# A change to a kernel

A Trainium2 kernel in raw Bass. Each change is traced through the code before it is run; then its result is given, and at the end why.

## The inputs

From the reference program:

~~~python
kernel_name = 'mk_early_fusion_d1_tok_img768_r4_4321bd'
~~~

The reference program's inputs, by name, type and shape:

~~~text
x: float32 [4, 3, 64, 64]
txt: float32 [4, 128, 192]
L0_tok_conv_w: float32 [192, 3, 4, 4]
L0_tok_conv_b: float32 [192]
L0_tok_k_w: float32 [96, 192]
L0_tok_k_b: float32 [96]
L0_tok_v_w: float32 [96, 192]
L0_tok_v_b: float32 [96]
L0_tok_q_w: float32 [96, 192]
L0_tok_q_b: float32 [96]
L0_tok_proj_w: float32 [192, 96]
L0_tok_proj_b: float32 [192]
L0_attn_Wqkv: float32 [192, 576]
L0_attn_bqkv: float32 [576]
L0_attn_Wb1: float32 [192, 128]
L0_attn_Wb2: float32 [128, 60]
L0_attn_temperature: float32 [1]
L0_attn_Wproj: float32 [192, 192]
L0_attn_bproj: float32 [192]
L0_attn_ln_w: float32 [192]
L0_attn_ln_b: float32 [192]
L0_attn_mn_w: float32 [16]
L0_attn_mn_b: float32 [16]
L0_ffn_router_w: float32 [8, 192]
L0_ffn_w1: float32 [8, 512, 192]
L0_ffn_w2: float32 [8, 192, 512]
~~~

## The kernel

This version passes the check below. Parts that the changes do not touch are left out, as marked.

~~~python
from contextlib import ExitStack
from math import log, prod
import concourse.bass as bass
from concourse import mybir
ALU = mybir.AluOpType
ACT = mybir.ActivationFunctionType
F32 = mybir.dt.float32
F16 = mybir.dt.float16
I32 = mybir.dt.int32
U32 = mybir.dt.uint32
AX_X = mybir.AxisListType.X
P = 128
B = 4
NI = 256
D = 192
DC = D // 2
KD = 96
NP1 = 3 * 4 * 4 + 1
CT = 3
T = B * CT
IT = NI // P
H = 12
DH = D // H
SLOT = 4 * DH
HG = P // SLOT
G = H // HG
GB = G // 2
VS = 64.0
FS = 16.0
VE = DH + 1
R = 128
E = 8
FI = 512
MC = FI // P
NS = T * 2 + E - 1
NSP = NS + 1
LEAD = 7
STEP = 8
LAG = 2
assert (NS - LEAD) % STEP == 0
WIN = STEP + LAG
WINDOWS = [0] + list(range(LEAD - LAG, NS - LAG, STEP))
assert WIN * 3 < 32 and LEAD <= WIN
NTOK = T * P
WS = 256.0
W1H, W1L = 0, FI
W1BH, W1BL = 2 * FI, 3 * FI
W2H = 4 * FI
W2L = W2H + MC * D
XW = W2L + MC * D
STG = 2048
EPS = 1e-5
PI = 3.141592653589793
RSQRT_MAGIC = float(0x5F3759DF)
NO_TOKEN = 100000.0
def build(nc, A, x2_dram, y_dram, out):
    with ExitStack() as ctx:
        def sb(name, shape, dt=F32):
            return ctx.enter_context(nc.sbuf_tensor(name, shape, dt))
        def sem(name):
            return ctx.enter_context(nc.semaphore(name))
        bank = [ctx.enter_context(nc.psum_tensor(f"bank{i}", [P, 512], F32)) for i in range(8)]
# ... lines 63 to 93 left out
        ident16 = sb("ident16", [P, P], F16)
        causal = sb("causal", [P, P])
        before = sb("before", [P, P])
# ... lines 97 to 137 left out
        sh = sb("sh", [P, T])
        xT = sb("xT", [P, 2, 3, P], F16)
        qk = sb("qk", [P, T, 2 * H, 4, DH], F16)
        ga = sb("ga", [P, T, 2 * H])
        gb = sb("gb", [P, T, 2 * H])
# ... lines 143 to 145 left out
        v32 = sb("v32", [P, T * H, DH])
        vg = sb("vg", [P, T * H, 2, VE], F16)
        state = sb("state", [P, G * HG * VE])
        st_half = sb("st_half", [P, 2, 2, G * HG * VE], F16)
        rden = sb("rden", [P, 2, H])
        osum = sb("osum", [P, CT * H])
        oT = sb("oT", [DC + 1, CT, 2, P])
        xr = sb("xr", [P, 2 * CT, 2 * D], F16)
        wr = sb("wr", [DC, 2, E])
        lg = sb("lg", [P, T, E])
        wx = sb("wx", [P, E * XW], F16)
        by_expert = wx[:].rearrange("p (e c) -> p e c", c=XW)
        iota_e = sb("iota_e", [P, E])
        iota_p = sb("iota_p", [P, P])
        iota_p16 = sb("iota_p16", [P, P], F16)
        row1 = sb("row1", [P, 1])
        choice1 = sb("choice1", [P, 2 * T])
# ... lines 163 to 170 left out
        at = [0]
        def carve(words):
            at[0] += words
            return late[:, at[0] - words:at[0]]
        cola = carve(T * P).bitcast(F16).rearrange("p (n c) -> p n c", c=P)
        cole = carve(2 * T * NSP).rearrange("p (n c) -> p n c", c=NSP)
        colb = carve(2 * T * NSP).bitcast(F16).rearrange("p (n v c) -> p n v c", v=2, c=NSP)
        src = sb("src", [P, 4, NSP])
        dst_row = sb("dst_row", [P, NSP], U32)
        tok_row = sb("tok_row", [P, NSP], U32)
        expf = sb("expf", [1, NSP])
        pow8 = sb("pow8", [1, WIN])
        packf = sb("packf", [1, len(WINDOWS), WIN])
        packs = sb("packs", [1, len(WINDOWS), 2])
        packi = sb("packi", [1, len(WINDOWS), 2], I32)
        expert = sb("expert", [1, len(WINDOWS)], I32)
        imp = sb("imp", [P, E])
        gate = sb("gate", [P, 2, T])
        xg = carve(4 * D).bitcast(F16).rearrange("p (k c) -> p k c", k=4)
        xe = carve(3 * P).bitcast(F16).rearrange("p (k c) -> p k c", k=2)
        act32 = carve(2 * FI).rearrange("p (k c) -> p k c", k=2)
        acth = carve(FI).bitcast(F16).rearrange("p (k c) -> p k c", k=2)
        actl = carve(FI).bitcast(F16).rearrange("p (k c) -> p k c", k=2)
        ye = carve(4 * D).rearrange("p (k c) -> p k c", k=4)
        s_tok_loaded = sem("tok_loaded")
        s_img_loaded = sem("img_loaded")
        s_txt_loaded = sem("txt_loaded")
        s_attn_loaded = sem("attn_loaded")
        s_const_ready = sem("const_ready")
        s_pool_step = sem("pool_step")
        s_axt_mm = sem("axt_mm")
        s_axt_ready = sem("axt_ready")
        s_setup_mm = sem("setup_mm")
        s_mt_ready = sem("mt_ready")
        s_wv_ready = sem("wv_ready")
        s_lnb_mm = sem("lnb_mm")
        s_mnb_mm = sem("mnb_mm")
        s_wq_ready = sem("wq_ready")
        s_wp_ready = sem("wp_ready")
        s_step = sem("step")
        s_ones_ready = sem("ones_ready")
        s_g_mm = sem("g_mm")
        s_g_ready = sem("g_ready")
        s_vp_mm = sem("vp_mm")
        s_vp_ready = sem("vp_ready")
# ... lines 216 to 283 left out
        s_w_low = sem("w_low")
        s_iota_ready = sem("iota_ready")
        s_ls_ready = sem("ls_ready")
        s_ex_ready = sem("ex_ready")
        s_pb_ready = sem("pb_ready")
        s_sel_ready = sem("sel_ready")
        s_rank_mm = sem("rank_mm")
        s_imp_mm = sem("imp_mm")
        s_onehot_ready = sem("onehot_ready")
        s_src_mm = sem("src_mm")
        s_rows_ready = sem("rows_ready")
        s_expert_ready = sem("expert_ready")
        s_xg_clear = sem("xg_clear")
        s_gathered = [sem(f"gathered{i}") for i in range(4)]
        s_scattered = [sem(f"scattered{i}") for i in range(4)]
        s_xe_mm = sem("xe_mm")
        s_xe_ready = sem("xe_ready")
        s_up_mm = sem("up_mm")
        s_act_ready = sem("act_ready")
        s_high_ready = sem("high_ready")
        s_low_ready = sem("low_ready")
        s_down_mm = sem("down_mm")
        s_y_ready = sem("y_ready")
        s_y_loaded = [sem(f"y_loaded{i}") for i in range(4)]
        s_sum_ready = sem("sum_ready")
        s_out_done = sem("out_done")
        PT, XT = T - CT, T - 2 * CT
        misc = [("tr", 0), ("tr", 1)]
        for t in range(T + 1):
            misc += [("o", t - 4)] * (0 <= t - 4 < PT) + [("x", t - 7)] * (0 <= t - 7 < XT) + [("tr", t + 2)] * (t + 2 < T)
        use = {k: n for n, k in enumerate(misc)}
        parts = {"w1a": (FI, P, W1H, W1L), "w1b": (FI, D - P, W1BH, W1BL), "w2": (MC * D, P, W2H, W2L)}
        jobs = [(k, e0) for k in parts for e0 in range(0, E, STG // parts[k][0])]
        loads = [sum(2 if k == "w1b" else 1 for k, _ in jobs[n % 2:n + 1:2]) for n in range(len(jobs))]
        def staged(n, rows=P):
            kind, e0 = jobs[n]
            width, low_rows, high, low = parts[kind]
            ne = STG // width
            return (stage[0:rows, n % 2, 0:ne * width].rearrange("p (e c) -> p e c", c=width),
                    by_expert[0:rows, e0:e0 + ne, high:high + width], by_expert[0:rows, e0:e0 + ne, low:low + width])
        def twice(t, n):
            return eb[:, t % 2, n * D:(n + 1) * D].rearrange("p (h e) -> p h e", e=DH).unsqueeze(2).broadcast_to([P, H, 2, DH])
        def half_of(t, n, low):
            heads = qk[:, t, n * H:(n + 1) * H]
            if n == 0:
                return heads[:, :, 2 * low:2 * low + 2, :]
            return heads.rearrange("p h (a b) e -> p h a b e", b=2)[:, :, :, low, :]
        yt = [v[:, 0:T * D].rearrange("p (t d) -> p t d", t=T) for v in (v32[:].rearrange("p t e -> p (t e)"), late)]
        block = ctx.enter_context(nc.Block())
        @block.sync
        def _(sp):
            for dst, src in ((cwb, A["cwb"]), (wtok, A["wtok"]), (btok, A["btok"]), (unit, A["unit"]), (pjt, A["pjt"]), (pjb, A["pjb"])):
                sp.dma_start(dst[:], src).then_inc(s_tok_loaded, 16)
            sp.dma_start(xp1, A["xp1"]).then_inc(s_img_loaded, 16)
            for b in range(B):
                sp.dma_start(h[:, CT * b + IT, :], A["txt"][b]).then_inc(s_txt_loaded, 16)
            for dst, src_ in ((wq, A["wq"]), (lnw[:], A["lnw"]), (lnb[:], A["lnb"]), (bq, A["bqkv"]),
                             (wb2[:], A["wb2"]), (wp[0:DC, :, :], A["wp"]), (mnw[:], A["mnw"]), (mnb[:], A["mnb"]),
                             (bp[DC:DC + 1, :], A["bproj"]), (temp[:], A["temp"]), (wr[:], A["wr"])):
                sp.dma_start(dst, src_).then_inc(s_attn_loaded, 16)
            sp.wait_ge(s_himg_mm, B)
            for n, (kind, e0) in enumerate(jobs):
                if n >= 2:
                    sp.wait_ge(s_w_low, n - 1)
                width = parts[kind][0]
                cols = STG // width * width
                w = A[kind][:, e0 * width:e0 * width + cols]
                if kind == "w1b":
                    for r in range(2):
                        sp.dma_start(stage[r * 64:(r + 1) * 64, n % 2, 0:cols], w).then_inc(s_w_loaded[n % 2], 16)
                else:
                    sp.dma_start(stage[:, n % 2, 0:cols], w).then_inc(s_w_loaded[n % 2], 16)
            for t in range(T):
                sp.wait_ge(s_xhi_ready, 2 * (t + 1))
                sp.wait_ge(s_xlo_ready, 2 * (t + 1))
                sp.dma_start(x2_dram[t * P:(t + 1) * P, :], xr[:, t % (2 * CT), :]).then_inc(s_x2_stored[t // CT % 2], 16)
            for k in range(4):
                sp.wait_ge(s_scattered[k], 16 * len(range(k, NS, 4)))
            for b in range(B):
                for k in range(2):
                    r0 = k * NTOK + b * CT * P
                    sp.dma_start(yt[k][:, b * CT:(b + 1) * CT, :], y_dram[r0:r0 + CT * P, :].rearrange("(c p) d -> p c d", p=P)).then_inc(s_y_loaded[b], 16)
            for b in range(B):
                sp.wait_ge(s_sum_ready, (b + 1) * CT)
                sp.dma_start(out[b].rearrange("(c p) d -> p c d", p=P), h[:, b * CT:(b + 1) * CT, :]).then_inc(s_out_done, 16)
            sp.wait_ge(s_out_done, 16 * B)
        @block.gpsimd
        def _(pool):
            step = [0]
            def link(ins):
                step[0] += 1
                ins.then_inc(s_pool_step, 1)
                pool.wait_ge(s_pool_step, step[0])
            pool.memset(ident[:], 0.0).then_inc(s_pool_step, 1)
            pool.memset(ident16[:], 0.0).then_inc(s_pool_step, 1)
            pool.memset(causal[:], FS ** -2).then_inc(s_pool_step, 1)
            pool.memset(before[:], 1.0).then_inc(s_pool_step, 1)
            pool.memset(headmask[:], FS ** -2).then_inc(s_pool_step, 1)
            pool.memset(ln_fs[:], log(FS)).then_inc(s_pool_step, 1)
            step[0] = 6
            pool.wait_ge(s_pool_step, 6)
            for m in (ident, ident16):
                pool.affine_select(out=m[:], in_=m[:], compare_op=ALU.not_equal, fill=1.0, base=0,
                                   pattern=[[-1, P]], channel_multiplier=1).then_inc(s_const_ready, 1)
            pool.affine_select(out=causal[:], in_=causal[:], compare_op=ALU.is_ge, fill=0.0, base=0,
                               pattern=[[1, P]], channel_multiplier=-1).then_inc(s_const_ready, 1)
            pool.affine_select(out=before[:], in_=before[:], compare_op=ALU.is_ge, fill=0.0, base=-1,
                               pattern=[[1, P]], channel_multiplier=-1).then_inc(s_const_ready, 1)
            link(pool.affine_select(out=headmask[:], in_=headmask[:], compare_op=ALU.is_ge, fill=0.0, base=0,
                                    pattern=[[0, G], [-SLOT, HG], [0, VE]], channel_multiplier=1))
            pool.affine_select(out=headmask[:], in_=headmask[:], compare_op=ALU.is_ge, fill=0.0, base=SLOT - 1,
                               pattern=[[0, G], [SLOT, HG], [0, VE]], channel_multiplier=-1).then_inc(s_const_ready, 1)
            for dst, pattern, base, mul in ((iota_e, [[1, E]], -E, 0), (iota_p, [[1, P]], 0, 0), (iota_p16, [[1, P]], 0, 0),
                                            (row1, [[0, 1]], 1, 1), (choice1, [[1, 2 * T]], 1, 0)):
                pool.iota(dst[:], pattern, base=base, channel_multiplier=mul, allow_small_or_imprecise_dtypes=True).then_inc(s_iota_ready, 1)
            for n in range(len(jobs)):
                w, high, low = staged(n, parts[jobs[n][0]][1])
                pool.wait_ge(s_w_high, n + 1)
                pool.tensor_tensor(low, w, high, ALU.subtract).then_inc(s_w_low, 1)
            def gather(i):
                if i >= 4:
                    pool.wait_ge(s_xe_mm, i - 3)
                pool.indirect_dma_start(xg[:, i % 4, :], None, x2_dram, bass.IndirectOffsetOnAxis(ap=tok_row[:, i:i + 1], axis=0),
                                        bounds_check=NTOK - 1, oob_is_err=False).then_inc(s_gathered[i % 4], 16)
            def scatter(i):
                pool.wait_ge(s_y_ready, i + 1)
                pool.indirect_dma_start(y_dram, bass.IndirectOffsetOnAxis(ap=dst_row[:, i:i + 1], axis=0), ye[:, i % 4, :], None,
                                        bounds_check=2 * NTOK - 1, oob_is_err=False).then_inc(s_scattered[i % 4], 16)
            pool.wait_ge(s_rank_mm, 1)
            pool.memset(xg, 0.0).then_inc(s_xg_clear, 1)
            pool.wait_ge(s_xg_clear, 1)
            for k in range(2):
                pool.wait_ge(s_x2_stored[k], 16 * T // 2)
            pool.wait_ge(s_rows_ready, 2)
            for i in range(4):
                gather(i)
            for i in range(NS + 3):
                if i + 4 < NSP:
                    gather(i + 4)
                if i >= 3:
                    scatter(i - 3)
        @block.tensor
        def _(pe):
# ... lines 427 to 436 left out
            pe.matmul(bank[2][0:NP1, 0:D], axt[:, 2, :], pjt, start=True, stop=False)
            pe.matmul(bank[2][0:NP1, 0:D], unit[:], pjb, start=False, stop=True).then_inc(s_setup_mm, 1)
            pe.wait_ge(s_img_loaded, 16)
            pe.wait_ge(s_mt_ready, 1)
# ... lines 441 to 455 left out
            def values(i):
                pe.wait_ge(s_wv_ready, 1)
                if i >= 2:
                    pe.wait_ge(s_vp_ready, i - 1)
                for n in range(IT):
                    m0 = (i * IT + n) * P
                    mm = pe.matmul(bank[5 + i % 2][:, n * D:(n + 1) * D], xp1[:, m0:m0 + P], wv, start=True, stop=True)
                mm.then_inc(s_vp_mm, 1)
# ... lines 464 to 508 left out
            def x_t(t):
                pe.wait_ge(s_xlow_ready, 2 * (t + 1))
                if t >= 2:
                    pe.wait_ge(s_xT_ready, t - 1)
                else:
                    pe.wait_ge(s_prob_ready, B * IT)
                ps = bank[t % 2][:, 0:3 * P // 2].bitcast(F16)
                for j in range(3):
                    mm = pe.transpose(ps[:, j * P:(j + 1) * P], xs[:, t % 2, j * P:(j + 1) * P], ident16[:])
                mm.then_inc(s_xT_mm, 1)
            def projected(out_, t, c0, c1, biased):
                x_, w = xT[:, t % 2], w_half[:, :, :, c0:c1]
                pe.matmul(out_, x_[:, 0], w[:, 0, 0], start=True, stop=False)
                pe.matmul(out_, x_[:, 1], w[:, 0, 0], start=False, stop=False)
                pe.matmul(out_, x_[:, 0], w[:, 1, 0], start=False, stop=False)
                pe.matmul(out_, x_[:, 2], w[:, 0, 1], start=False, stop=False)
                for v in range(2):
                    pe.matmul(out_[:, 0:biased], ones16[:], bias_half[:, v, c0:c0 + biased], start=False, stop=False)
                return pe.matmul(out_, x_[0:D - P, 2], w[0:D - P, 1, 1], start=False, stop=True)
# ... lines 528 to 541 left out
            def hidden_t(t):
                pe.wait_ge(s_g1_ready, t + 1)
                if t >= 1:
                    pe.wait_ge(s_gT_ready, t)
                pe.transpose(bank[6][:, 0:P], g1[:, t % 2, :], ident[:]).then_inc(s_gT_mm, 1)
            def params(t):
                pe.wait_ge(s_gT_ready, t + 1)
                if t >= 1:
                    pe.wait_ge(s_pr_ready, t)
                pe.matmul(bank[7][:, 0:4 * H], g1T[:, t % 2, :], wb2[:], start=True, stop=True).then_inc(s_pr_mm, 1)
# ... lines 552 to 561 left out
            def take(u):
                if u == 0:
                    pe.wait_ge(s_xT_ready, T)
                else:
                    pe.wait_ge(s_t0_free, u)
                    pe.wait_ge(s_t1_free, u)
            def heads_t(t):
                u = use["tr", t]
                take(u)
                pe.wait_ge(s_feat_ready, 2 * (t + 1))
                for half, full in ((0, s_t0_full), (1, s_t1_full)):
                    for g in range(G):
                        h0 = half * H + g * HG
                        mm = pe.transpose(bank[half][:, 0:G * P // 2].bitcast(F16)[:, g * P:(g + 1) * P], qk[:, t, h0:h0 + HG].rearrange("p h s e -> p (h s e)"), ident16[:])
                    mm.then_inc(full, 1)
            def scores_of(i, n):
                return bank[2 + 2 * i + n]
# ... lines 579 to 627 left out
            def outputs_t(t):
                b, c = divmod(t, CT)
                u = use["o", t]
                take(u)
                pe.wait_ge(s_ohat_ready, b + 1)
                for j in range(2):
                    mm = pe.transpose(bank[0][0:DC, j * P:(j + 1) * P],
                                      o[:, b % 2, c * H:(c + 1) * H, :].rearrange("p h e -> p (h e)")[:, j * DC:(j + 1) * DC], ident[:])
                mm.then_inc(s_t0_full, 1)
            def project(t):
                u = use["o", t]
                pe.wait_ge(s_t0_free, u + 1)
                if t == 0:
                    pe.wait_ge(s_wp_ready, 3)
                for j in range(2):
                    mm = pe.matmul(bank[1][:, 0:D], oT[0:DC + j, u % 2, j, :], wp[0:DC + j, j, :], start=(j == 0), stop=(j == 1))
                mm.then_inc(s_t1_full, 1)
# ... lines 645 to 718 left out
            pe.matmul(bank[5][:, 0:T * E], ones[:], pb.rearrange("p t e -> p (t e)"), start=True, stop=True).then_inc(s_imp_mm, 1)
            pe.wait_ge(s_onehot_ready, 2)
            for n in range(2 * T):
                mm = pe.matmul(bank[2][:, 0:2 * NSP], cola[:, n, :], colb[:, n, :, :].rearrange("p v j -> p (v j)"), start=(n == 0), stop=(n == 2 * T - 1))
            mm.then_inc(s_src_mm, 1)
            def rows_t(i, k, rnd, first=False):
                pe.wait_ge(s_gathered[k], 16 * (rnd + 1))
                if not first:
                    pe.wait_ge(s_xe_ready, i - 1)
                ps = bank[k % 2][:, 0:3 * P // 2].bitcast(F16)
                for j in range(3):
                    mm = pe.transpose(ps[:, j * P:(j + 1) * P], xg[:, k, j * P:(j + 1) * P], ident16[:])
                mm.then_inc(s_xe_mm, 1)
            def weights(n, count=WIN):
                word = pe.value_load(expert[0:1, bass.ds(n, 1)], min_val=0, max_val=8 ** WIN - 1)
                return [wx[:, bass.ds(pe.snap(((word >> 3 * k) & 7) * XW), XW)] for k in range(count)]
            def up(i, k, w, first=False):
                pe.wait_ge(s_xe_ready, i + 1)
                if not first:
                    pe.wait_ge(s_high_ready, i - 1)
                k %= 2
                for m in range(MC):
                    o_ = bank[2 + k][:, m * P:(m + 1) * P]
                    c = m * P
                    pe.matmul(o_, w[:, W1H + c:W1H + c + P], xe[:, k, 0:P], start=True, stop=False)
                    pe.matmul(o_, w[:, W1H + c:W1H + c + P], xe[:, k, P:2 * P], start=False, stop=False)
                    pe.matmul(o_, w[:, W1L + c:W1L + c + P], xe[:, k, 0:P], start=False, stop=False)
                    pe.matmul(o_, w[:, W1BH + c:W1BH + c + P], xe[:, k, 2 * P:3 * P], start=False, stop=False)
                    mm = pe.matmul(o_, w[0:D - P, W1BL + c:W1BL + c + P], xe[0:D - P, k, 2 * P:3 * P], start=False, stop=True)
                mm.then_inc(s_up_mm, 1)
            def down(i, k, w, first=False):
                pe.wait_ge(s_low_ready, i + 1)
                if not first:
                    pe.wait_ge(s_y_ready, i - 1)
                k %= 2
                o_ = bank[4 + k][:, 0:D]
                for m in range(MC):
                    c = slice(m * P, (m + 1) * P)
                    d = m * D
                    pe.matmul(o_, acth[:, k, c], w[:, W2H + d:W2H + d + D], start=(m == 0), stop=False)
                    pe.matmul(o_, acth[:, k, c], w[:, W2L + d:W2L + d + D], start=False, stop=False)
                    mm = pe.matmul(o_, actl[:, k, c], w[:, W2H + d:W2H + d + D], start=False, stop=(m == MC - 1))
                mm.then_inc(s_down_mm, 1)
            pe.wait_ge(s_w_low, len(jobs))
            pe.wait_ge(s_expert_ready, 1)
            rows_t(0, 0, 0, first=True)
            rows_t(1, 1, 0, first=True)
            w = weights(0, LEAD)
            up(0, 0, w[0], first=True)
            rows_t(2, 2, 0)
            up(1, 1, w[1], first=True)
            for i in range(LAG, LEAD):
                rows_t(i + 1, (i + 1) % 4, (i + 1) // 4)
                up(i, i % 4, w[i])
                down(i - LAG, (i - LAG) % 4, w[i - LAG], first=(i < 4))
            with pe.Fori(0, (NS - LEAD) // STEP) as j:
                w = weights(j + 1)
                for k in range(LEAD, LEAD + STEP):
                    i = STEP * j + k
                    rows_t(i + 1, (k + 1) % 4, STEP // 4 * j + (k + 1) // 4)
                    up(i, k % 4, w[k - LEAD + LAG])
                    down(i - LAG, (k - LAG) % 4, w[k - LEAD])
            w = weights(len(WINDOWS) - 1)
            for i in range(NS - LAG, NS):
                down(i, i % 4, w[i - WINDOWS[-1]])
        @block.scalar
        def _(act):
            act.wait_ge(s_setup_mm, 2)
            act.activation(wv, bank[2][0:NP1, 0:D], ACT.Copy).then_inc(s_wv_ready, 1)
            for i in range(2):
                act.wait_ge(s_g_mm, i + 1)
                act.activation(gsb[:, i * 512:(i + 1) * 512], bank[7][0:NP1, :], ACT.Copy).then_inc(s_g_ready, 1)
            for i in range(B):
                act.wait_ge(s_vp_mm, i + 1)
                act.activation(vs[:, i * IT:(i + 1) * IT, :].rearrange("p a d -> p (a d)"), bank[5 + i % 2][:, 0:IT * D], ACT.Copy).then_inc(s_vp_ready, 1)
            def softmax(b):
                act.wait_ge(s_nbias_ready, b + 1)
                if b >= 2:
                    act.wait_ge(s_pT_mm, b - 1)
                for n in range(IT):
                    i = b * IT + n
                    act.activation(prob[:, b % 2, n, :], bank[b % 2][:, n * NI:(n + 1) * NI], ACT.Exp, bias=nbias[:, i:i + 1],
                                   scale=KD ** -0.5, accum_out=rsum[:, i:i + 1]).then_inc(s_prob_ready, 1)
            def himg(b):
                act.wait_ge(s_himg_mm, b + 1)
                act.wait_ge(s_rinv_ready, b + 1)
                for n in range(IT):
                    i = b * IT + n
                    act.activation(h[:, b * CT + n, :], bank[5 + b % 2][:, n * D:(n + 1) * D], ACT.Copy, scale=rinv[:, i:i + 1]).then_inc(s_himg_ready, 1)
            softmax(0)
            softmax(1)
            act.wait_ge(s_wq_ready, 4)
            act.activation(w_half[:, 0, :, :], wq, ACT.Copy).then_inc(s_wqhigh_ready, 1)
            act.activation(bias_half[:, 0, :], bq, ACT.Copy).then_inc(s_wqhigh_ready, 1)
            for b in range(B):
                himg(b)
                if b + 2 < B:
                    softmax(b + 2)
            def x_high(t):
                act.wait_ge(s_xn_ready, t + 1)
                if t >= 2:
                    act.wait_ge(s_xT_mm, t - 1)
                act.activation(xs[:, t % 2, 0:P], xn[:, t % 2, 0:P], ACT.Copy).then_inc(s_xhigh_ready, 1)
                act.activation(xs[:, t % 2, 2 * P:P + D], xn[:, t % 2, P:D], ACT.Copy).then_inc(s_xhigh_ready, 1)
            x_high(0)
            x_high(1)
            for t in range(T + 2):
                if t < T:
# ... lines 827 to 835 left out
                    act.activation(th[:, t % 2, :], bank[4 + t % 2][:, D:D + R], ACT.Tanh, scale=sh[:, t:t + 1]).then_inc(s_tanh_ready, 1)
                    act.activation(v32[:, t * H:(t + 1) * H, :], bank[4 + t % 2][:, 0:D].rearrange("p (h e) -> p h e", e=DH), ACT.Copy,
                                   scale=1.0 / VS).then_inc(s_v_ready, 1)
                    act.wait_ge(s_f32_ready, t + 1)
                    for n in range(2):
                        act.activation(half_of(t, n, 0), twice(t, n), ACT.Copy).then_inc(s_fhigh_ready, 1)
                if 1 <= t <= T:
                    act.wait_ge(s_gT_mm, t)
                    if t >= 3:
                        act.wait_ge(s_pr_mm, t - 2)
                    act.activation(g1T[:, (t - 1) % 2, :], bank[6][:, 0:P], ACT.Copy).then_inc(s_gT_ready, 1)
                if t >= 2:
                    act.wait_ge(s_pr_mm, t - 1)
                    act.activation(pr[:, t - 2, :], bank[7][:, 0:4 * H], ACT.Copy, scale=sh[:, t - 2:t - 1]).then_inc(s_pr_ready, 1)
            act.wait_ge(s_pr_ready, T)
            act.activation(ga[:], pr[:, :, 0:2 * H], ACT.Tanh, scale=0.5).then_inc(s_ga_ready, 1)
# ... lines 852 to 858 left out
            def heads_t(t):
                u = use["tr", t]
                if t >= 2:
                    act.wait_ge(s_at_mm, t - 1)
                    act.wait_ge(s_num_mm, t - 1)
                act.wait_ge(s_t0_full, u + 1)
                act.activation(qT[:, t % 2, :], bank[0][:, 0:G * P // 2].bitcast(F16), ACT.Copy).then_inc(s_t0_free, 1)
                act.wait_ge(s_t1_full, u + 1)
                act.activation(kT[:, t % 2, :], bank[1][:, 0:G * P // 2].bitcast(F16), ACT.Copy).then_inc(s_t1_free, 1)
            def values_high(b):
                act.wait_ge(s_gated, b + 1)
                act.activation(vg[:, b * CT * H:(b + 1) * CT * H, 0, 0:DH], v32[:, b * CT * H:(b + 1) * CT * H, :], ACT.Copy).then_inc(s_vhigh_ready, 1)
            def rows_high(b):
                for c in range(CT):
                    act.wait_ge(s_x2_ready, b * CT + c + 1)
                    if b >= 2:
                        act.wait_ge(s_x2_stored[b % 2], 16 * CT)
                    xrow = xr[:, b % 2 * CT + c, :]
                    act.activation(xrow[:, 0:P], x2[:, b % 2, c, 0:P], ACT.Copy).then_inc(s_xhi_ready, 1)
                    act.activation(xrow[:, 2 * P:P + D], x2[:, b % 2, c, P:D], ACT.Copy).then_inc(s_xhi_ready, 1)
            heads_t(0)
            heads_t(1)
            values_high(0)
            for t in range(T + 1):
                if t < T:
                    for n in range(4):
# ... lines 885 to 887 left out
                        i, g0 = n // 2, n % 2 * GB
                        act.activation(at_half[:, 0, i, g0:g0 + GB, :], atm[:, i, g0:g0 + GB, :], ACT.Copy).then_inc(s_athigh_ready, 1)
                    if t % CT < 2:
                        n = t // CT * 2 + t % CT
                        act.wait_ge(s_state32, n + 1)
                        act.activation(st_half[:, t % 2, 0, :], state[:], ACT.Copy).then_inc(s_sthigh_ready, 1)
                if 1 <= t and t + 1 < T:
                    heads_t(t + 1)
                if 0 <= t - 4 < PT:
                    u = use["o", t - 4]
                    act.wait_ge(s_t0_full, u + 1)
                    act.activation(oT[0:DC, u % 2, :, :].rearrange("p c n -> p (c n)"), bank[0][0:DC, 0:2 * P], ACT.Copy).then_inc(s_t0_free, 1)
                if t % CT == 1 and t // CT + 1 < B:
                    values_high(t // CT + 1)
# ... lines 902 to 904 left out
                if 0 <= t - 7 < XT:
                    u = use["x", t - 7]
                    act.wait_ge(s_t0_full, u + 1)
                    act.activation(x2T[:, (t - 7) % 2, :, :].rearrange("p c n -> p (c n)"), bank[0][0:DC, 0:2 * P], ACT.Copy).then_inc(s_t0_free, 1)
                    act.wait_ge(s_t1_full, u + 1)
                    act.activation(lg[:, t - 7, :], bank[1][:, 0:E], ACT.Copy).then_inc(s_t1_free, 1)
                if t < len(jobs):
                    w, high, _low = staged(t)
                    act.wait_ge(s_w_loaded[t % 2], 16 * loads[t])
                    act.activation(w, w, ACT.Copy, scale=WS).then_inc(s_w_scaled, 1)
                    act.wait_ge(s_w_scaled, t + 1)
                    act.activation(high, w, ACT.Copy).then_inc(s_w_high, 1)
            act.wait_ge(s_t1_full, len(misc))
            for i, w in ((0, 4 * P), (1, 2 * P)):
                act.wait_ge(s_last_oT_mm, i + 1)
                act.activation(oT[0:DC, 2 * i:2 * i + w // (2 * P), :, :].rearrange("p b c n -> p (b c n)"), bank[2 + i][0:DC, 0:w], ACT.Copy).then_inc(s_last_oT, 1)
            for b in range(B - 2, B):
                n = 2 * (b - B + 2)
                if n:
                    act.wait_ge(s_last_route, 1)
                for i, w in ((0, 4 * P), (1, 2 * P)):
                    act.wait_ge(s_last_xT_mm, n + i + 1)
                    act.activation(x2T[:, 2 * i:2 * i + w // (2 * P), :, :].rearrange("p b c n -> p (b c n)"),
                                   bank[(2 if n else 6) + i][0:DC, 0:w], ACT.Copy).then_inc(s_last_xT, 1)
                act.wait_ge(s_last_route, n // 2 + 1)
                act.activation(lg[:, b * CT:(b + 1) * CT, :].rearrange("p t e -> p (t e)"), bank[n // 2][:, 0:CT * E], ACT.Copy).then_inc(s_last_logits, 1)
                rows_high(b)
            act.wait_ge(s_ls_ready, 1)
            act.activation(ex, ls, ACT.Exp).then_inc(s_ex_ready, 1)
            def silu(i, k, first=False):
                act.wait_ge(s_up_mm, i + 1)
                if not first:
                    act.wait_ge(s_low_ready, i - 1)
                    act.wait_ge(s_down_mm, i - 1)
                act.activation(act32[:, k, :], bank[2 + k][:, :], ACT.Silu, scale=1.0 / WS).then_inc(s_act_ready, 1)
                act.activation(acth[:, k, :], bank[2 + k][:, :], ACT.Silu, scale=1.0 / WS).then_inc(s_high_ready, 1)
            silu(0, 0, first=True)
            silu(1, 1, first=True)
            for i in range(2, LEAD):
                silu(i, i % 2)
            with act.Fori(0, (NS - LEAD) // 4) as j:
                for k in range(LEAD, LEAD + 4):
                    silu(4 * j + k, k % 2)
        @block.vector
        def _(dve):
            step = [0]
            def link(ins):
                step[0] += 1
                ins.then_inc(s_step, 1)
                dve.wait_ge(s_step, step[0])
            def rsqrt(y, a, w):
                sq = nwt[:, 5, 0:w]
                yi = y.bitcast(I32)
                link(dve.tensor_scalar(yi, a.bitcast(I32), 1, None, ALU.logical_shift_right))
                link(dve.tensor_scalar(yi, yi, -1.0, RSQRT_MAGIC, ALU.mult, ALU.add))
                for _ in range(3):
                    link(dve.tensor_tensor(sq, y, y, ALU.mult))
                    link(dve.scalar_tensor_tensor(out=sq, in0=sq, scalar=-0.5, in1=a, op0=ALU.mult, op1=ALU.mult))
                    link(dve.scalar_tensor_tensor(out=y, in0=sq, scalar=1.5, in1=y, op0=ALU.add, op1=ALU.mult))
            dve.memset(ones[:], 1.0).then_inc(s_ones_ready, 1)
            dve.memset(ones16[:], 1.0).then_inc(s_ones_ready, 1)
            dve.memset(oT[DC:DC + 1, :, :, :], 1.0).then_inc(s_ones_ready, 1)
            link(dve.memset(vg[:, :, 0, DH:VE], 1.0))
            link(dve.memset(vg[:, :, 1, DH:VE], 0.0))
            dve.wait_ge(s_axt_mm, 1)
# ... lines 970 to 972 left out
            def negmax(b):
                dve.wait_ge(s_score_mm, b + 1)
                i = b * IT
                link(dve.tensor_reduce(nmax[:, i:i + IT], bank[b % 2][:, :].rearrange("p (n m) -> p n m", n=IT), AX_X, ALU.max, negate=True))
                dve.tensor_scalar(nbias[:, i:i + IT], nmax[:, i:i + IT], KD ** -0.5, None, ALU.mult).then_inc(s_nbias_ready, 1)
# ... lines 978 to 993 left out
            def moments(t, src):
                link(dve.bn_stats(stat[:, t, :], src))
                link(dve.bn_aggr(mv[:, t, :], stat[:, t, :]))
# ... lines 997 to 999 left out
            dve.wait_ge(s_wqhigh_ready, 2)
            dve.tensor_tensor(w_half[:, 1, 0, :], wq[:, 0, :], w_half[:, 0, 0, :], ALU.subtract).then_inc(s_wqlow_ready, 1)
            dve.tensor_tensor(w_half[0:D - P, 1, 1, :], wq[0:D - P, 1, :], w_half[0:D - P, 0, 1, :], ALU.subtract).then_inc(s_wqlow_ready, 1)
            dve.tensor_tensor(bias_half[:, 1, :], bq, bias_half[:, 0, :], ALU.subtract).then_inc(s_wqlow_ready, 1)
            for b in range(B):
                dve.wait_ge(s_prob_ready, IT * (b + 1))
# ... lines 1006 to 1030 left out
            def normalize(t):
                if t >= 2:
                    dve.wait_ge(s_xlow_ready, 2 * (t - 1))
                dve.tensor_scalar(xn[:, t % 2, :], h[:, t, :], r12[:, t:t + 1], nmr[:, t:t + 1], ALU.mult, ALU.add).then_inc(s_xn_ready, 1)
            def x_low(t):
                dve.wait_ge(s_xhigh_ready, 2 * (t + 1))
                dve.tensor_tensor(xs[:, t % 2, P:2 * P], xn[:, t % 2, 0:P], xs[:, t % 2, 0:P], ALU.subtract).then_inc(s_xlow_ready, 1)
                dve.tensor_tensor(xs[:, t % 2, P + D:2 * D], xn[:, t % 2, P:D], xs[:, t % 2, 2 * P:P + D], ALU.subtract).then_inc(s_xlow_ready, 1)
            def x_t(t):
                dve.wait_ge(s_xT_mm, t + 1)
                if t >= 2:
                    dve.wait_ge(s_vb_mm, t - 1)
                dve.tensor_copy(xT[:, t % 2, :, :].rearrange("p c n -> p (c n)"), bank[t % 2][:, 0:3 * P // 2].bitcast(F16)).then_inc(s_xT_ready, 1)
            normalize(0)
            normalize(1)
# ... lines 1046 to 1048 left out
            def features_low(t):
                for n in range(2):
                    dve.wait_ge(s_fhigh_ready, 2 * t + n + 1)
                    dve.tensor_tensor(half_of(t, n, 1), twice(t, n), half_of(t, n, 0), ALU.subtract).then_inc(s_feat_ready, 1)
            for t in range(T):
                if t + 1 < T:
# ... lines 1055 to 1072 left out
            dve.wait_ge(s_ga_ready, 2)
            dve.tensor_tensor(gc[:], gb[:, :, 0:H], gb[:, :, H:2 * H], ALU.subtract).then_inc(s_dph_ready, 1)
            link(dve.tensor_scalar(ga[:], ga[:], 1.0, None, ALU.add))
            link(dve.tensor_tensor(ga[:, :, 0:H], ga[:, :, 0:H], ga[:, :, H:2 * H], ALU.mult))
# ... lines 1077 to 1084 left out
            def gated_values(b):
                w = slice(b * CT * H, (b + 1) * CT * H)
                g_ = gate1[:].rearrange("p t h -> p (t h)")[:, w]
                dve.tensor_tensor(v32[:, w, :], v32[:, w, :], g_.unsqueeze(2).broadcast_to([P, CT * H, DH]), ALU.mult).then_inc(s_gated, 1)
            def values_low(b):
                w = slice(b * CT * H, (b + 1) * CT * H)
                dve.wait_ge(s_vhigh_ready, b + 1)
                dve.tensor_tensor(vg[:, w, 1, 0:DH], v32[:, w, :], vg[:, w, 0, 0:DH], ALU.subtract).then_inc(s_vg_ready, 1)
            def second_norm(b):
                t0 = b * CT
# ... lines 1095 to 1104 left out
            def rows_low(b):
                for cc in range(CT):
                    dve.wait_ge(s_xhi_ready, 2 * (b * CT + cc + 1))
                    xrow, xf = xr[:, b % 2 * CT + cc, :], x2[:, b % 2, cc, :]
                    dve.tensor_tensor(xrow[:, P:2 * P], xf[:, 0:P], xrow[:, 0:P], ALU.subtract).then_inc(s_xlo_ready, 1)
                    dve.tensor_tensor(xrow[:, P + D:2 * D], xf[:, P:D], xrow[:, 2 * P:P + D], ALU.subtract).then_inc(s_xlo_ready, 1)
            gated_values(0)
            values_low(0)
            for t in range(T + 1):
# ... lines 1114 to 1136 left out
                if t < T:
# ... lines 1138 to 1141 left out
                    for n in range(4):
                        i, g0 = n // 2, n % 2 * GB
                        dve.wait_ge(s_athigh_ready, 4 * t + n + 1)
                        dve.tensor_tensor(at_half[:, 1, i, g0:g0 + GB, :], atm[:, i, g0:g0 + GB, :], at_half[:, 0, i, g0:g0 + GB, :],
                                          ALU.subtract).then_inc(s_atlow_ready, 1)
                    if c < 2:
                        dve.wait_ge(s_sthigh_ready, 2 * b + c + 1)
                        dve.tensor_tensor(st_half[:, t % 2, 1, :], state[:], st_half[:, t % 2, 0, :], ALU.subtract).then_inc(s_state_ready, 1)
                if 0 <= t - 5 and (t - 5) % CT == CT - 1:
                    second_norm((t - 5) // CT)
# ... lines 1152 to 1172 left out
            def bt(v, n=E):
                return v.unsqueeze(2).broadcast_to([P, T, n])
            def be(v):
                return v.unsqueeze(1).broadcast_to([P, T, E])
# ... lines 1177 to 1204 left out
            link(dve.tensor_reduce(mx, lg[:], AX_X, ALU.max))
            dve.tensor_tensor(ls, lg[:], bt(mx), ALU.subtract).then_inc(s_ls_ready, 1)
            dve.wait_ge(s_ls_ready, 1)
            def first_of(eq, dst):
                link(dve.tensor_tensor(eq, eq, be(iota_e[:]), ALU.mult))
                link(dve.tensor_reduce(mx, eq, AX_X, ALU.min))
                link(dve.tensor_tensor(dst, be(iota_e[:]), bt(mx), ALU.is_equal))
# ... lines 1212 to 1229 left out
            link(dve.tensor_tensor_scan(cnt[:, 1, :], ones[:, 0:E], cnt[:, 0, :], 0.0, ALU.mult, ALU.add))
            link(dve.tensor_tensor(cnt[:, 2, :], cnt[:, 1, :], cnt[:, 0, :], ALU.subtract))
            link(dve.tensor_tensor(inc, inc, tot, ALU.subtract))
            link(dve.tensor_tensor(tmp, bank[0][:, 0:T * E].rearrange("p (t e) -> p t e", e=E), inc.rearrange("p e t -> p t e"), ALU.add))
            link(dve.tensor_scalar(cnt[:, 3, :], cnt[:, 2, :], float(P), None, ALU.mult))
# ... lines 1235 to 1252 left out
            link(dve.tensor_scalar(expf[:], expf[:], float(E - 1), None, ALU.min))
            for n, i in enumerate(WINDOWS):
                ins = dve.tensor_tensor(packf[:, n, :], expf[:, i:i + WIN], pow8[:], ALU.mult)
            link(ins)
            link(dve.tensor_reduce(packs[:], packf[:].rearrange("p n (a k) -> p n a k", a=2), AX_X, ALU.add))
            link(dve.tensor_copy(packi[:], packs[:]))
            link(dve.tensor_scalar(packi[:, :, 1], packi[:, :, 1], 3 * WIN // 2, None, ALU.logical_shift_left))
            dve.tensor_tensor(expert[:], packi[:, :, 0], packi[:, :, 1], ALU.bitwise_or).then_inc(s_expert_ready, 1)
            dve.wait_ge(s_src_mm, 1)
            link(dve.tensor_copy(src[:, 0:2, :].rearrange("p v j -> p (v j)"), bank[2][:, 0:2 * NSP]))
            link(dve.scalar_tensor_tensor(out=src[:, 2, :], in0=src[:, 1, :], scalar=float(P), in1=src[:, 0, :], op0=ALU.mult, op1=ALU.add))
            link(dve.tensor_scalar(src[:, 3, :], src[:, 0, :], 0.0, NO_TOKEN, ALU.is_equal, ALU.mult))
            link(dve.tensor_tensor(src[:, 2, :], src[:, 2, :], src[:, 3, :], ALU.add))
            dve.tensor_scalar(dst_row[:], src[:, 2, :], -float(P + 1), None, ALU.add).then_inc(s_rows_ready, 1)
            link(dve.tensor_scalar(src[:, 3, :], src[:, 2, :], float(NTOK + P + 1), -float(NTOK), ALU.is_ge, ALU.mult))
            link(dve.tensor_tensor(src[:, 3, :], src[:, 3, :], src[:, 2, :], ALU.add))
            dve.tensor_scalar(tok_row[:], src[:, 3, :], -float(P + 1), None, ALU.add).then_inc(s_rows_ready, 1)
            def rows_t(i, k, first=False):
                dve.wait_ge(s_xe_mm, i + 1)
                if not first:
                    dve.wait_ge(s_up_mm, i - 1)
                dve.tensor_copy(xe[:, k, :], bank[k][:, 0:3 * P // 2].bitcast(F16)).then_inc(s_xe_ready, 1)
            def low(i, k, first=False):
                dve.wait_ge(s_high_ready, i + 1)
                if not first:
                    dve.wait_ge(s_down_mm, i - 1)
                dve.tensor_tensor(actl[:, k, :], act32[:, k, :], acth[:, k, :], ALU.subtract).then_inc(s_low_ready, 1)
            def result(i, k, rnd=None):
                dve.wait_ge(s_down_mm, i + 1)
                if rnd is not None:
                    dve.wait_ge(s_scattered[k], 16 * rnd)
                dve.tensor_scalar(ye[:, k, :], bank[4 + k % 2][:, 0:D], 1.0 / WS, None, ALU.mult).then_inc(s_y_ready, 1)
            dve.wait_ge(s_imp_mm, 1)
            link(dve.tensor_reduce(imp[:], bank[5][:, 0:T * E].rearrange("p (t e) -> p e t", e=E), AX_X, ALU.add))
            link(dve.tensor_scalar(imp[:], imp[:], 0.1, 0.91, ALU.mult, ALU.add))
            for k, ek, bk in ((0, e1, b1), (1, e2, b2)):
                link(dve.tensor_tensor(ls, sel[:, k, :, :], ex, ALU.mult))
                link(dve.tensor_reduce(ek, ls, AX_X, ALU.add))
                link(dve.tensor_tensor(ls, sel[:, k, :, :], be(imp[:]), ALU.mult))
                link(dve.tensor_reduce(bk, ls, AX_X, ALU.add))
            link(dve.tensor_tensor(e1, e1, b2, ALU.mult))
            link(dve.tensor_tensor(e2, e2, b1, ALU.mult))
            link(dve.tensor_tensor(z, e1, e2, ALU.add))
            link(dve.reciprocal(rs, z))
            link(dve.tensor_tensor(gate[:, 0, :], e1, rs, ALU.mult))
            link(dve.tensor_tensor(gate[:, 1, :], e2, rs, ALU.mult))
            rows_t(0, 0, first=True)
            rows_t(1, 1, first=True)
            low(0, 0, first=True)
            rows_t(2, 0)
            low(1, 1, first=True)
            for i in range(2, LEAD):
                rows_t(i + 1, (i + 1) % 2)
                result(i - 2, (i - 2) % 4, rnd=(i - 2) // 4 or None)
                low(i, i % 2)
            with dve.Fori(0, (NS - LEAD) // 4) as j:
                for k in range(LEAD, LEAD + 4):
                    i = 4 * j + k
                    rows_t(i + 1, (k + 1) % 2)
                    result(i - 2, (k - 2) % 4, rnd=j + (k - 2) // 4)
                    low(i, k % 2)
            for i in range(NS - 2, NS):
                result(i, i % 4, rnd=i // 4)
            for b in range(B):
                dve.wait_ge(s_y_loaded[b], 32)
                for t in range(b * CT, (b + 1) * CT):
                    link(dve.scalar_tensor_tensor(out=h[:, t, :], in0=yt[0][:, t, :], scalar=gate[:, 0, t:t + 1], in1=h[:, t, :], op0=ALU.mult, op1=ALU.add))
                    dve.scalar_tensor_tensor(out=h[:, t, :], in0=yt[1][:, t, :], scalar=gate[:, 1, t:t + 1], in1=h[:, t, :],
                                             op0=ALU.mult, op1=ALU.add).then_inc(s_sum_ready, 1)
def kernel(**inputs):
    import numpy as np
    import concourse.bacc as _bacc
    from concourse.bass_utils import run_bass_kernel_spmd as _run
    a = {k: np.asarray(v) for k, v in inputs.items()}
    f32 = np.float32
    two = lambda w: np.ascontiguousarray(w.reshape(2, DC, -1).transpose(1, 0, 2))
    rest_twice = lambda w: np.stack([w[0:P], np.concatenate([w[P:D], w[P:D]], 0)], 1)
    unit = np.zeros((1, NP1), f32)
    unit[0, NP1 - 1] = 1.0
    x = a["x"].reshape(B, 3, 16, 4, 16, 4).transpose(1, 3, 5, 0, 2, 4).reshape(48, B * NI)
    wb2 = a["L0_attn_Wb2"].reshape(R, H, 5)
    lay = {
# ... lines 1335 to 1348 left out
        "mnw": np.tile(a["L0_attn_mn_w"], DC // DH)[:, None],
        "mnb": np.tile(a["L0_attn_mn_b"], DC // DH)[:, None],
        "bproj": a["L0_attn_bproj"][None],
        "temp": np.broadcast_to(a["L0_attn_temperature"][None], (P, 1)),
        "wr": two(a["L0_ffn_router_w"].T),
        "w1a": a["L0_ffn_w1"].transpose(2, 0, 1).reshape(D, E * FI)[0:P],
        "w1b": a["L0_ffn_w1"].transpose(2, 0, 1).reshape(D, E * FI)[P:D],
        "w2": a["L0_ffn_w2"].transpose(2, 0, 1).reshape(MC, P, E, D).transpose(1, 2, 0, 3).reshape(P, E * MC * D),
    }
    nc = _bacc.Bacc("TRN2", target_bir_lowering=False, num_devices=1)
    arrays = {f"in_{k}": np.ascontiguousarray(v) for k, v in lay.items()}
    aps = {k: nc.dram_tensor(f"in_{k}", arrays[f"in_{k}"].shape, F32, kind="ExternalInput").ap() for k in lay}
    x2_dram = nc.dram_tensor("x2_rows", (NTOK, 2 * D), F16, kind="Internal").ap()
    y_dram = nc.dram_tensor("y_rows", (2 * NTOK, D), F32, kind="Internal").ap()
    out = nc.dram_tensor("out_0", (B, CT * P, D), F32, kind="ExternalOutput").ap()
# ... lines 1364 to 1367 left out
~~~

## The check

Each version is built for the chip and then run in the instruction-level simulator with its race detector on. The run must end, and the outputs must be finite and agree with the reference within bounds. A version can fail by a data race, a semaphore race, a deadlock, NaN or inf, wrong values, a read of memory that it has not written, or a refusal by the build. The simulator fills memory that was never written with NaN and refuses most reads of bytes that still belong to an earlier tile. The race detector takes semaphore waits and drains, with what follows from them, as order. Queue order serves between TensorE's matmuls and transposes, except in the row-tile case below; on another engine it does not order a compute instruction's write after an earlier compute instruction's read, whatever the distance. It also counts as data races, when nothing orders them, two engines on one PSUM bank and 32-partition quadrant, reads included; two matmuls from different row tiles of one tiling mode into one bank and quadrant; and two Pool instructions in which different Q7 cores both read or both write the same 16 partitions, the cores being counted from each operand's start partition. A wait on an engine's compute instruction covers its earlier compute instructions. Most reads of SBUF or PSUM bytes last written under another tensor's name are refused, padding included.

## Change 1, to the kernel above

~~~diff
--- before.py
+++ after.py
@@ -191,6 +191,7 @@
         act32 = carve(2 * FI).rearrange("p (k c) -> p k c", k=2)
         acth = carve(FI).bitcast(F16).rearrange("p (k c) -> p k c", k=2)
         actl = carve(FI).bitcast(F16).rearrange("p (k c) -> p k c", k=2)
+        actT = carve(2 * FI).bitcast(F16).rearrange("p (k v n) -> p k v n", k=2, v=2)
         ye = carve(4 * D).rearrange("p (k c) -> p k c", k=4)
         s_tok_loaded = sem("tok_loaded")
         s_img_loaded = sem("img_loaded")
@@ -302,6 +303,9 @@
         s_act_ready = sem("act_ready")
         s_high_ready = sem("high_ready")
         s_low_ready = sem("low_ready")
+        s_actT_mm = sem("actT_mm")
+        s_actT_high = sem("actT_high")
+        s_actT_low = sem("actT_low")
         s_down_mm = sem("down_mm")
         s_y_ready = sem("y_ready")
         s_y_loaded = [sem(f"y_loaded{i}") for i in range(4)]
@@ -737,17 +741,26 @@
                 if not first:
                     pe.wait_ge(s_high_ready, i - 1)
                 k %= 2
-                for m in range(MC):
-                    o_ = bank[2 + k][:, m * P:(m + 1) * P]
-                    c = m * P
-                    pe.matmul(o_, w[:, W1H + c:W1H + c + P], xe[:, k, 0:P], start=True, stop=False)
-                    pe.matmul(o_, w[:, W1H + c:W1H + c + P], xe[:, k, P:2 * P], start=False, stop=False)
-                    pe.matmul(o_, w[:, W1L + c:W1L + c + P], xe[:, k, 0:P], start=False, stop=False)
-                    pe.matmul(o_, w[:, W1BH + c:W1BH + c + P], xe[:, k, 2 * P:3 * P], start=False, stop=False)
-                    mm = pe.matmul(o_, w[0:D - P, W1BL + c:W1BL + c + P], xe[0:D - P, k, 2 * P:3 * P], start=False, stop=True)
-                mm.then_inc(s_up_mm, 1)
+                o_ = bank[2 + k][:, :]
+                pe.matmul(o_, xe[:, k, 0:P], w[:, W1H:W1H + FI], start=True, stop=False)
+                pe.matmul(o_, xe[:, k, P:2 * P], w[:, W1H:W1H + FI], start=False, stop=False)
+                pe.matmul(o_, xe[:, k, 0:P], w[:, W1L:W1L + FI], start=False, stop=False)
+                pe.matmul(o_, xe[:, k, 2 * P:3 * P], w[:, W1BH:W1BH + FI], start=False, stop=False)
+                pe.matmul(o_, xe[0:D - P, k, 2 * P:3 * P], w[0:D - P, W1BL:W1BL + FI], start=False, stop=True).then_inc(s_up_mm, 1)
+            def act_t(i, k, first=False):
+                pe.wait_ge(s_low_ready, i + 1)
+                if not first:
+                    pe.wait_ge(s_actT_high, i)
+                    pe.wait_ge(s_actT_low, i)
+                k %= 2
+                for v, half in enumerate((acth, actl)):
+                    ps = bank[6 + v][:, 0:FI // 2].bitcast(F16)
+                    for m in range(MC):
+                        mm = pe.transpose(ps[:, m * P:(m + 1) * P], half[:, k, m * P:(m + 1) * P], ident16[:])
+                mm.then_inc(s_actT_mm, 1)
             def down(i, k, w, first=False):
-                pe.wait_ge(s_low_ready, i + 1)
+                pe.wait_ge(s_actT_high, i + 1)
+                pe.wait_ge(s_actT_low, i + 1)
                 if not first:
                     pe.wait_ge(s_y_ready, i - 1)
                 k %= 2
@@ -755,9 +768,9 @@
                 for m in range(MC):
                     c = slice(m * P, (m + 1) * P)
                     d = m * D
-                    pe.matmul(o_, acth[:, k, c], w[:, W2H + d:W2H + d + D], start=(m == 0), stop=False)
-                    pe.matmul(o_, acth[:, k, c], w[:, W2L + d:W2L + d + D], start=False, stop=False)
-                    mm = pe.matmul(o_, actl[:, k, c], w[:, W2H + d:W2H + d + D], start=False, stop=(m == MC - 1))
+                    pe.matmul(o_, actT[:, k, 0, c], w[:, W2H + d:W2H + d + D], start=(m == 0), stop=False)
+                    pe.matmul(o_, actT[:, k, 1, c], w[:, W2H + d:W2H + d + D], start=False, stop=False)
+                    mm = pe.matmul(o_, actT[:, k, 0, c], w[:, W2L + d:W2L + d + D], start=False, stop=(m == MC - 1))
                 mm.then_inc(s_down_mm, 1)
             pe.wait_ge(s_w_low, len(jobs))
             pe.wait_ge(s_expert_ready, 1)
@@ -767,9 +780,11 @@
             up(0, 0, w[0], first=True)
             rows_t(2, 2, 0)
             up(1, 1, w[1], first=True)
+            act_t(0, 0, first=True)
             for i in range(LAG, LEAD):
                 rows_t(i + 1, (i + 1) % 4, (i + 1) // 4)
                 up(i, i % 4, w[i])
+                act_t(i - 1, i - 1)
                 down(i - LAG, (i - LAG) % 4, w[i - LAG], first=(i < 4))
             with pe.Fori(0, (NS - LEAD) // STEP) as j:
                 w = weights(j + 1)
@@ -777,7 +792,9 @@
                     i = STEP * j + k
                     rows_t(i + 1, (k + 1) % 4, STEP // 4 * j + (k + 1) // 4)
                     up(i, k % 4, w[k - LEAD + LAG])
+                    act_t(i - 1, k - 1)
                     down(i - LAG, (k - LAG) % 4, w[k - LEAD])
+            act_t(NS - 1, NS - 1)
             w = weights(len(WINDOWS) - 1)
             for i in range(NS - LAG, NS):
                 down(i, i % 4, w[i - WINDOWS[-1]])
@@ -935,16 +952,23 @@
                 act.wait_ge(s_up_mm, i + 1)
                 if not first:
                     act.wait_ge(s_low_ready, i - 1)
-                    act.wait_ge(s_down_mm, i - 1)
+                    act.wait_ge(s_actT_mm, i - 1)
                 act.activation(act32[:, k, :], bank[2 + k][:, :], ACT.Silu, scale=1.0 / WS).then_inc(s_act_ready, 1)
                 act.activation(acth[:, k, :], bank[2 + k][:, :], ACT.Silu, scale=1.0 / WS).then_inc(s_high_ready, 1)
+            def high_t(i, k, first=False):
+                act.wait_ge(s_actT_mm, i + 1)
+                if not first:
+                    act.wait_ge(s_down_mm, i - 1)
+                act.activation(actT[:, k, 0, :], bank[6][:, 0:FI // 2].bitcast(F16), ACT.Copy).then_inc(s_actT_high, 1)
             silu(0, 0, first=True)
-            silu(1, 1, first=True)
-            for i in range(2, LEAD):
-                silu(i, i % 2)
+            for i in range(1, LEAD):
+                silu(i, i % 2, first=(i < 2))
+                high_t(i - 1, (i - 1) % 2, first=(i < 3))
             with act.Fori(0, (NS - LEAD) // 4) as j:
                 for k in range(LEAD, LEAD + 4):
                     silu(4 * j + k, k % 2)
+                    high_t(4 * j + k - 1, (k - 1) % 2)
+            high_t(NS - 1, (NS - 1) % 2)
         @block.vector
         def _(dve):
             step = [0]
@@ -1275,8 +1299,13 @@
             def low(i, k, first=False):
                 dve.wait_ge(s_high_ready, i + 1)
                 if not first:
+                    dve.wait_ge(s_actT_mm, i - 1)
+                dve.tensor_tensor(actl[:, k, :], act32[:, k, :], acth[:, k, :], ALU.subtract).then_inc(s_low_ready, 1)
+            def low_t(i, k, first=False):
+                dve.wait_ge(s_actT_mm, i + 1)
+                if not first:
                     dve.wait_ge(s_down_mm, i - 1)
-                dve.tensor_tensor(actl[:, k, :], act32[:, k, :], acth[:, k, :], ALU.subtract).then_inc(s_low_ready, 1)
+                dve.tensor_copy(actT[:, k, 1, :], bank[7][:, 0:FI // 2].bitcast(F16)).then_inc(s_actT_low, 1)
             def result(i, k, rnd=None):
                 dve.wait_ge(s_down_mm, i + 1)
                 if rnd is not None:
@@ -1300,17 +1329,21 @@
             rows_t(1, 1, first=True)
             low(0, 0, first=True)
             rows_t(2, 0)
+            low_t(0, 0, first=True)
             low(1, 1, first=True)
             for i in range(2, LEAD):
                 rows_t(i + 1, (i + 1) % 2)
+                low_t(i - 1, (i - 1) % 2, first=(i < 3))
+                low(i, i % 2)
                 result(i - 2, (i - 2) % 4, rnd=(i - 2) // 4 or None)
-                low(i, i % 2)
             with dve.Fori(0, (NS - LEAD) // 4) as j:
                 for k in range(LEAD, LEAD + 4):
                     i = 4 * j + k
                     rows_t(i + 1, (k + 1) % 2)
+                    low_t(i - 1, (k - 1) % 2)
+                    low(i, k % 2)
                     result(i - 2, (k - 2) % 4, rnd=j + (k - 2) // 4)
-                    low(i, k % 2)
+            low_t(NS - 1, (NS - 1) % 2)
             for i in range(NS - 2, NS):
                 result(i, i % 4, rnd=i // 4)
             for b in range(B):
~~~

### Trace

**Step 1. The hunks in order.**
- `actT = carve(2 * FI)`: a new view in `late`, placed before `ye`, so `ye` moves up 1024 words.
- Three semaphores: `s_actT_mm`, `s_actT_high`, `s_actT_low`.
- PE `up`: operands swapped. `xe` is stationary, 512 weight columns move, and the output is all of `bank[2 + k]`.
- PE `act_t`: new. It transposes `acth`/`actl` into banks 6 and 7.
- PE `down`: waits on the two actT counts and reads `actT`; three products are reordered.
- PE prologue, `Fori` and tail: `act_t` calls.
- ACT `silu`: the `s_down_mm` wait becomes `s_actT_mm`. `high_t` is new, with calls.
- DVE `low`: the same swap of waits. `low_t` is new, and `result` moves after `low`.

**Step 2. Space in `late`.** Words carved up to `actl`: 1536+768+768+768+384+1024+512+512 = 6272. `actT` takes 6272..7296 and `ye` 7296..8064, where the old end was 7040. Does `late` hold 8064 words? Its declaration is in the left-out lines, as are the sizes of other tensors, so no total can be formed. It stays an open risk. The view itself: 1024 words are 2048 fp16 = 2 × 2 × 512, matching `p k v n`. `yt[1]` covers words 0..2304, clear of `actT` and `ye`.

**Step 3. Orientation of `up`.** `xe[:, k, 0:P]` is [128 features, 128 tokens]; the moving operand is [128, 512] fp16. The output is [128 tokens, 512 hidden] fp32 = 2048 bytes, exactly one bank, within the Trainium skill's limit of 512 output columns. The five products pair as before: high·W1H, low·W1H, high·W1L, the third chunk with W1BH on 128 rows, and rows 0..63 with W1BL. One `start=True` opens one group over the bank and the other four add. The values match, transposed.

**Step 4. Transposing back.** Block m of `acth` is [tokens, hidden m·128..]. Its transpose lands in fp16 columns m·128..(m+1)·128 of bank 6 and becomes [hidden, tokens]. `ps` has 256 words = 512 fp16, 1 KiB of the bank. Output dtype equals input dtype. The Trainium skill's PSUM page says that 2-byte transposes write aligned words correctly for even, unit-step runs and clear only bits, not data, so four in one bank with no accumulation are sound. `down` uses `actT[:, k, 0, c]` with W2H block m, rows = hidden m·128+p, as the `w2` layout gives. The products are hi·W2H, lo·W2H, hi·W2L, the same three. ACT reads bank 6 and DVE bank 7, both as fp16 reads, which are allowed.

**Step 5. First use of banks 6 and 7.** Could an older read still be open? `act_t(0)` waits `s_low_ready` ≥ 1. That is DVE's `low(0)`, which waited on `silu(0)`'s `s_high_ready`. Both engines' earlier instructions are therefore covered, including the `x2T` copies from banks 6 and 7. Left-out readers on those engines are covered the same way.

**Step 6. Bank reuse.** `act_t(1)` waits `s_actT_high` ≥ 1 and `s_actT_low` ≥ 1, so both reads for item 0 are over. At i = 15 in the loop, `act_t(14, 14)` waits for 14 and 14, meaning `high_t(13)` and `low_t(13)` are done. The readers wait `s_actT_mm` ≥ i+1, attached to the last of eight transposes, and that wait covers the earlier ones. There is no bank conflict.

**Step 7. The removed `s_down_mm` waits.** `silu(i)` overwrites `acth[k]` and `act32[k]`. The readers are now `low(i-2)`, closed by `s_low_ready` ≥ i-1, and `act_t(i-2)`, closed by `s_actT_mm` ≥ i-1. `low(i)` overwrites `actl[k]`, whose only reader is `act_t(i-2)`; its wait is the same count. `down` reads neither buffer any more.

**Step 8. `actT` slots.** `high_t(2)` and `low_t(2)` rewrite slot 0, which `down(0)` reads. In ACT's i = 3 trip `first=(i < 3)` is false, so it waits `s_down_mm` ≥ 1, and DVE does likewise. Items 0 and 1 write fresh slots. `down(i)` waits i+1 on both copies, so each half is written before it is read.

**Step 9. Deadlock, prologue.** PE: rows0, rows1, up0, rows2, up1, act_t0. DVE: rows0, rows1, low0, rows2, low_t0, low1. Low0 needs silu0, which needs up0. Rows2 on DVE needs `s_xe_mm` 3 and `s_up_mm` 1, both met. Act_t0 needs low0, which is earlier. ACT `silu(1)` needs up1, then `high_t(0)` needs act_t0. PE i = 2: rows3, up2 (`s_high_ready` ≥ 1), act_t1 (low 2, copies 1 and 1), down0. DVE i = 2: rows3, low_t1, low2 (silu2 needs up2 and `s_actT_mm` ≥ 1), result0. Everything proceeds.

**Step 10. A middle trip, i = 15.** PE: rows16 (`s_xe_ready` ≥ 15), up15 (`s_high_ready` ≥ 14), act_t14 (low 15), down13 (`s_y_ready` ≥ 12). DVE low14 came in trip 14 ahead of result12, and silu14 needed only up14. ACT silu15 needs up15 and `s_low_ready` ≥ 14, then high_t14. DVE low_t14 waits act_t14 and down12; low15 waits silu15; result13 waits down13, which needs only copies of item 13. No wait points forward around a cycle. Would the old order, result before low, have mattered? In either order, `act_t` never waits behind a `down` that follows it.

**Step 11. Pool with the moved `result`.** `result(4)` waits `s_scattered[0]` ≥ 16. `scatter(0)` follows `gather(7)`, which needs `s_xe_mm` ≥ 4, long met. The `ye` slots keep their scattered-count guard.

**Step 12. Last trips.** NS = 31. PE's last trip is i = 30: act_t29, down28. Then `act_t(30, 30)` (slot 0) needs low30, in DVE's last trip, and high_t29/low_t29. ACT makes 6 trips of 4 and ends with `high_t(30, 0)`; DVE with `low_t(30, 0)`; both wait `s_down_mm` ≥ 29, which down28 gives. Down29 waits for 30 and down30 for 31. Loop parities agree: `k - 1` and `4*j + k - 1` share parity, as 4 and 8 are even. Each new semaphore is incremented only by one engine's compute instructions and is never cleared, so no count is ambiguous.

**Step 13. NaN through the transpose.** `xg` is cleared first and skipped rows keep older finite rows, so `acth` is finite in all 128 rows.

**Step 14. Weighing.** No ordering or layout fault appears. The riskiest new accesses are the bank 6 and 7 rewrites, closed by `pe.wait_ge(s_actT_high, i)` and `pe.wait_ge(s_actT_low, i)`. What remains is the unseen size of `late`, which would show as a build refusal. The forecast is a pass.

Verdict before the run: it passes the check (chance of passing: 84 in 100).

### Result

The version passed the check.

## Why change 1 passed

A near version failed with a data race:

~~~text
PsumBankConflict: PSUM bank conflict (core 0): Activation READ(bank6) and the earlier DVE READ(bank6) both use PSUM bank 6, partitions 0-31, and nothing orders them: the earlier instruction is DVE instruction #669 and engine Activation is only synchronized with DVE instructions through #667.
Prior Instruction I-5946 : DVE TensorCopy wait:S[actT_mm]>=1 out=[dt.float16@qk_set+13056:[[18432, 128], [1, 512]]] in=[dt.float16@bank6_set+512:[[1024, 128], [1, 512]]]  update:S[actT_low]++1
[cut]
~~~

From that version to this one:

~~~diff
--- before.py
+++ after.py
@@ -751,11 +751,11 @@
                 pe.wait_ge(s_low_ready, i + 1)
                 if not first:
-                    pe.wait_ge(s_actT_high, i - 1)
-                    pe.wait_ge(s_actT_low, i - 1)
+                    pe.wait_ge(s_actT_high, i)
+                    pe.wait_ge(s_actT_low, i)
                 k %= 2
-                ps = bank[6 + k][:, :].bitcast(F16)
                 for v, half in enumerate((acth, actl)):
+                    ps = bank[6 + v][:, 0:FI // 2].bitcast(F16)
                     for m in range(MC):
-                        mm = pe.transpose(ps[:, v * FI + m * P:v * FI + (m + 1) * P], half[:, k, m * P:(m + 1) * P], ident16[:])
+                        mm = pe.transpose(ps[:, m * P:(m + 1) * P], half[:, k, m * P:(m + 1) * P], ident16[:])
                 mm.then_inc(s_actT_mm, 1)
             def down(i, k, w, first=False):
@@ -785,5 +785,5 @@
                 rows_t(i + 1, (i + 1) % 4, (i + 1) // 4)
                 up(i, i % 4, w[i])
-                act_t(i - 1, i - 1, first=(i < 3))
+                act_t(i - 1, i - 1)
                 down(i - LAG, (i - LAG) % 4, w[i - LAG], first=(i < 4))
             with pe.Fori(0, (NS - LEAD) // STEP) as j:
@@ -960,5 +960,5 @@
                 if not first:
                     act.wait_ge(s_down_mm, i - 1)
-                act.activation(actT[:, k, 0, :], bank[6 + k][:, 0:FI // 2].bitcast(F16), ACT.Copy).then_inc(s_actT_high, 1)
+                act.activation(actT[:, k, 0, :], bank[6][:, 0:FI // 2].bitcast(F16), ACT.Copy).then_inc(s_actT_high, 1)
             silu(0, 0, first=True)
             for i in range(1, LEAD):
@@ -1306,5 +1306,5 @@
                 if not first:
                     dve.wait_ge(s_down_mm, i - 1)
-                dve.tensor_copy(actT[:, k, 1, :], bank[6 + k][:, FI // 2:FI].bitcast(F16)).then_inc(s_actT_low, 1)
+                dve.tensor_copy(actT[:, k, 1, :], bank[7][:, 0:FI // 2].bitcast(F16)).then_inc(s_actT_low, 1)
             def result(i, k, rnd=None):
                 dve.wait_ge(s_down_mm, i + 1)
~~~

The easiest place to break was the pair of copies out of PSUM. `high_t` on ACT and `low_t` on DVE both wait for the same `s_actT_mm` count, and nothing orders one copy against the other. They are safe only because each engine has its own bank. `ps = bank[6 + v][:, 0:FI // 2].bitcast(F16)` puts `acth` in bank 6 and `actl` in bank 7, `high_t` reads `bank[6]`, and `low_t` reads `bank[7]`. With one bank per half, both items share it, so `act_t` waits for `s_actT_high` and `s_actT_low` to reach `i` before it overwrites.

The near version chose the bank by item, `bank[6 + k]`, and put both halves in it. For item 0, DVE read bank 6 from fp16 offset 512, as the message shows with `wait:S[actT_mm]>=1`. ACT read bank 6 too, likely in `high_t(0)`. Disjoint columns do not help. The deciding rule is in the message, and the Trainium skill's PSUM page agrees: two engines on one bank and quadrant collide, even when both read. That page reports errors and wrong data on trn2 for a ScalarE read beside a VectorE read. The near version was not run on a chip.

The trace in hindsight. The forecast was right. Steps 4 and 6 decided it, with ACT on bank 6, DVE on bank 7 and both counts awaited before a rewrite. They never said that the two reads are unordered, and step 14 credited only the waits.

Step 6 names a call that the loop does not make: at i = 15, j is 1 and k is 7, so the call is `act_t(14, 6)`; the parity and the waits are the same. Step 10 is false twice. "silu14 needed only up14": it also waits for `s_low_ready` and `s_actT_mm` to reach 13. "down13, which needs only copies of item 13": it also waits `s_y_ready` ≥ 12.

Step 2's doubt is settled: the message's output row has 18432 fp16 elements, or 9216 words, above 8064, and its offset 13056 is 2 × 6272 + 512. Step 5 holds for the unseen readers of banks 6 and 7 too: only ScalarE and VectorE read PSUM, and the left-out lines of both come before `silu(0)` and `low(0)`, which its wait covers.

To carry over. When one matmul or transpose count releases both ScalarE and VectorE to read its PSUM output, check that the two reads lie in different banks or quadrants, or that a wait orders them; disjoint columns of one bank are not enough.
